# A change to a kernel

A Trainium2 kernel in raw Bass. Each change is traced through the code before it is run; then its result is given, and at the end why.

## The inputs

From the reference program:

~~~python
kernel_name = 'mk_decoder_preln_d1_seqx_r4_6592c0'
~~~

The reference program's inputs, by name, type and shape:

~~~text
x: float32 [32, 100, 256]
ctx_1024: float32 [32, 361, 256]
mask_Bx1x1xS2_if1: int32 [32, 1, 1, 361]
L0_attn_wq: float32 [1024, 256]
L0_attn_wk: float32 [1024, 256]
L0_attn_wv: float32 [1024, 256]
L0_attn_wo: float32 [256, 1024]
L0_xattn_Wq: float32 [256, 256]
L0_xattn_bq: float32 [256]
L0_xattn_Wk: float32 [256, 256]
L0_xattn_bk: float32 [256]
L0_xattn_Wv: float32 [256, 256]
L0_xattn_bv: float32 [256]
L0_xattn_Wo: float32 [256, 256]
L0_xattn_bo: float32 [256]
L0_ffn_centroids: float32 [8, 256]
L0_ffn_w1: float32 [8, 256, 1024]
L0_ffn_b1: float32 [8, 1024]
L0_ffn_w2: float32 [8, 1024, 256]
L0_ffn_b2: float32 [8, 256]
L0_ffn_gamma: float32 [8, 256]
L0_ffn_beta: float32 [8, 256]
~~~

## The kernel

This version passes the check below. Parts that the changes do not touch are left out, as marked.

~~~python
from contextlib import ExitStack
import concourse.bass as bass
from concourse import mybir
F32 = mybir.dt.float32
F32R = mybir.dt.float32r
I32 = mybir.dt.int32
U32 = mybir.dt.uint32
ALU = mybir.AluOpType
ACT = mybir.ActivationFunctionType
AX_X = mybir.AxisListType.X
B, S, D = 32, 100, 256
KD = D // 128
EPS = 1e-5
H1, HD1 = 16, 64
O1 = H1 * HD1
QUAD = 4
QUADS = B // QUAD
QT_TOK = QUAD * S
GH = 4
GB = H1 // GH
GQ = QUAD * GB
ROWS = S * O1 // HD1
NT = O1 // 128
# ... lines 24 to 26 left out
KT = [121, 121, 119]
# ... lines 28 to 32 left out
T = 256
TILES = (B * S + E * (T - 1)) // T
SLOTS = TILES * T
ROWW = D + 1
# ... lines 37 to 41 left out
def constants(nc, c):
    with nc.semaphore("pool_step") as pool_step, nc.Block() as block:
# ... lines 44 to 73 left out
def reach(eng, semaphore, value):
    if isinstance(value, int) and value <= 0:
        return
    eng.wait_ge(semaphore, value)
def at_batch(tensor, b, cols):
    if isinstance(b, int):
        return tensor[:, b, cols]
    return tensor[:, bass.ds(b, 1), cols].rearrange("p b d -> p (b d)")
def self_attention(nc, c, x, wqkT, wvT, woT, v_dram, xs):
    with ExitStack() as ctx:
        def sb(name, shape, dt=F32):
            return ctx.enter_context(nc.sbuf_tensor(name, shape, dt))
        def psum(name, shape, dt=F32):
# ... lines 87 to 92 stand in the diff
        stats = sb("stats", [S, QUAD, 6])
        mv = sb("mv", [S, QUAD, 2])
        var_eps = sb("var_eps", [S, QUAD])
        rstd = sb("rstd", [S, QUAD])
        xn = sb("xn", [S, QUAD, D])
        x_hi = sb("x_hi", [128, KD, QT_TOK], F32R)
# ... lines 99 to 107 stand in the diff
        o_norm = sb("o_norm", [S, 2, GH * HD1])
        o_hi = sb("o_hi", [128, 2, ROWS // 2], F32R)
        o_lo = sb("o_lo", [128, 2, ROWS // 2], F32R)
        ps_p = [psum(f"ps_p{i}", [128, 512]) for i in range(2)]
        ps_s = [psum(f"ps_s{i}", [128, 512]) for i in range(2)]
# ... lines 113 to 117 left out
        pool_passed = sem("pool_passed_a")
# ... lines 119 to 126 left out
        eps_added = sem("eps_added")
        rstd_ready = sem("rstd_ready")
        xn_ready = sem("xn_ready")
        filled = sem("filled")
        drained_act = sem("drained_act")
# ... lines 132 to 137 stand in the diff
        shifted_ready = sem("shifted_ready")
        probs_ready = sem("probs_ready")
        pv_ready = sem("pv_ready")
        recip_ready = sem("recip_ready")
        o_ready = sem("o_ready")
# ... lines 143 to 147 left out
        FQ, FV = KD, KD + 2 * NT
        FILLS = FV + 2 * QUAD
        def bank(f):
            return ps_s[f] if f < KD else ps_t[f % 2] if f < FQ + 2 else ps_p[f % 2]
        def values_in(r):
            return range(FV, FV + 4) if r < 0 else range(FV + 4 + 2 * r, FV + 6 + 2 * r) if r < 2 else ()
        ROUNDS = GQ // 2
        AHEAD = {ROUNDS + 1: (FQ, FQ + 1), ROUNDS + 2: (FQ + 2, FQ + 3)}
        TAIL = 3
        def batch_of(g):
            return 2 * (g // (2 * GB)) + g % 2
        def quarter_of(g):
            return g % (2 * GB) // 2
        def in_round(r):
            return (2 * r, 2 * r + 1) if 0 <= r < ROUNDS else ()
        def last_round_of_pair(r):
            return 0 <= r < ROUNDS and r % GB == GB - 1
        def spread(copy, f, a):
            t, dst = (f - FQ) // 2, (q_t if (f - FQ) % 2 == 0 else k_t)
            src = bank(f)[64 * a:64 * a + 64, 0:QT_TOK].rearrange("p (i s) -> p i s", s=S)
            for odd in range(2):
                out = dst[64 * odd:64 * odd + 64, :, :].rearrange("p i (s c) -> p i s c", c=H1)[:, :, :, 2 * t + a]
                ins = copy(out, src[:, odd::2, :])
            return ins
        def turned_part(g, a, odd):
            src = ps_ot[64 * a:64 * a + 64, 0:4 * S].rearrange("p (g w k two) -> p g w k two", g=2, w=2, two=2)
            base = quarter_of(g) * GH * S // 2
            hi, lo = (t[64 * odd:64 * odd + 64, :, base:base + GH * S // 2].rearrange(
                "p g (w a k) -> p g w a k", w=2, a=2)[:, :, :, a, :] for t in (o_hi, o_lo))
            return src[:, :, :, :, odd], hi, lo
        block = ctx.enter_context(nc.Block())
        @block.sync
        def _(sp):
            for q in range(QUADS):
# ... lines 182 to 184 left out
            sp.wait_ge(x_loaded, 16 * (QUADS - 1))
            sp.dma_start(xs.rearrange("(k p) d -> p k d", p=128),
                         c.empty[:].unsqueeze(1).to_broadcast([128, SLOTS // 128, ROWW])).then_inc(c.xs_cleared, 16)
            with sp.Fori(0, QUADS) as q:
                for pair in (0, 2):
                    for i in (pair, pair + 1):
# ... lines 191 to 197 stand in the diff
                                     v_dram[bass.ds(q * QUAD + i, 1)].rearrange(
                                         "b s n -> (b s n)").rearrange(
                                         "(h j d) -> j h d", j=S, d=HD1)).then_inc(v_loaded[i], 16)
        @block.scalar
        def _(act):
            for i, w in enumerate((wqkT[:, 0:O1], wqkT[:, O1:2 * O1], wvT, woT)):
# ... lines 204 to 208 left out
                if i >= 1:
                    act.wait_ge(w_loaded[i - 1], 16)
                    act.copy(w_hi[:, i - 1], w_stage[:, (i - 1) % 2]).then_inc(w_hi_ready, 1)
            act.wait_ge(w_loaded[3], 16)
            act.copy(w_hi[:, 3], w_stage[:, 1]).then_inc(w_hi_ready, 1)
            def leading_bits(q):
                for k in range(KD):
                    act.wait_ge(filled, q * FILLS + (k + 1))
                    act.copy(x_hi[:, k], bank(k)[:, 0:QT_TOK]).then_inc(drained_act, 1)
# ... lines 218 to 231 stand in the diff
                        if not last:
                            heads_out(q + 1, f)
                    for g in in_round(r - 1):
                        act.wait_ge(shifted_ready, q * GQ + (g + 1))
                        if g >= 2:
# ... lines 237 to 242 stand in the diff
                            act.wait_ge(y_ready, q * QUAD + 2)
                        for a in range(2):
                            for odd in range(2):
                                src, hi, _ = turned_part(g, a, odd)
                                act.copy(hi, src).then_inc(ot_copied_act, 1)
            leading_bits(0)
            for f in range(FQ, FQ + 4):
                heads_out(0, f)
            with act.Fori(0, QUADS - 1) as q:
                quad(q, False)
            quad(QUADS - 1, True)
# ... lines 254 to 259 stand in the diff
                pool.tensor_scalar(var_eps[:], mv[:, :, 1], EPS, None, ALU.add).then_inc(eps_added, 1)
                pool.wait_ge(eps_added, q + 1)
                pool.tensor_tensor(rstd[:], var_eps[:], c.minus_half[0:S, 0:QUAD], ALU.pow).then_inc(rstd_ready, 1)
            inverse_root(0)
# ... lines 264 to 278 stand in the diff
        def _(dve):
            def add_stats(q, i):
                dve.bn_stats(stats[:, i], at_batch(c.x, q * QUAD + i, slice(0, D))).then_inc(stats_ready, 1)
            def moments(q):
                dve.wait_ge(stats_ready, q * QUAD + QUAD)
                dve.sem_inc(dve_passed, 1)
# ... lines 285 to 295 left out
            def normalize(q, i):
                dve.wait_ge(rstd_ready, q + 1)
                dve.tensor_scalar(xn[:, i], at_batch(c.x, q * QUAD + i, slice(0, D)), mv[:, i, 0:1],
# ... lines 299 to 304 left out
            dve.wait_ge(x_loaded, 16 * (QUADS - 1))
            def trailing_bits(q):
                for k in range(KD):
                    dve.wait_ge(drained_act, q * FILLS + (k + 1))
                    dve.tensor_tensor(x_lo[:, k], bank(k)[:, 0:QT_TOK], x_hi[:, k].bitcast(F32),
                                      ALU.subtract).then_inc(drained_dve, 1)
            def heads_out(q, f):
                dve.wait_ge(filled, q * FILLS + (f + 1))
                spread(dve.tensor_copy, f, 1).then_inc(drained_dve, 1)
            def quad(q, last):
                for f in range(FQ + 4, FV):
                    heads_out(q, f)
                    n = f - (FQ + 4)
                    if n < QUAD and not last:
                        add_stats(q + 1, n)
                    if n == QUAD and not last:
                        moments(q + 1)
# ... lines 322 to 337 stand in the diff
                        o = ps_o[g % 2][0:S, 0:GH * (HD1 + 1)].rearrange("p (h d) -> p h d", h=GH)
                        dve.reciprocal(recip[:, g % 2], o[:, :, HD1]).then_inc(recip_ready, 1)
                        dve.wait_ge(recip_ready, q * GQ + (g + 1))
                        if g >= 2:
                            dve.wait_ge(ot_ready, q * GQ + (g - 1))
                        dve.tensor_tensor(o_norm[:, g % 2].rearrange("p (h d) -> p h d", h=GH), o[:, :, 0:HD1],
                                          recip[:, g % 2].unsqueeze(2).to_broadcast([S, GH, HD1]),
                                          ALU.mult).then_inc(o_ready, 1)
                    if r == ROUNDS and not last:
# ... lines 347 to 350 left out
                    for g in in_round(r - 3):
                        if last_round_of_pair(r - 3):
                            i = batch_of(g)
                            dve.wait_ge(y_ready, q * QUAD + (i - i % 2 + 2))
                            xb = at_batch(c.x, q * QUAD + i, slice(0, D))
                            dve.tensor_tensor(xb, ps_y[i // 2][0:S, D * (i % 2):D * (i % 2 + 1)], xb,
                                              ALU.add).then_inc(x1_ready, 1)
                    for g in in_round(r - 2)[0:1]:
                        if g == 2 * GB:
                            dve.wait_ge(y_ready, q * QUAD + 2)
                        for a in range(2):
                            dve.wait_ge(ot_copied_act, q * 2 * GQ + (2 * g + 2 * a + 2))
                            for odd in range(2):
                                src, hi, lo = turned_part(g, a, odd)
                                dve.tensor_tensor(lo, src, hi.bitcast(F32), ALU.subtract).then_inc(ot_copied_dve, 1)
# ... lines 366 to 368 left out
            with dve.Fori(0, QUADS - 1) as q:
                quad(q, False)
            quad(QUADS - 1, True)
        @block.tensor
        def _(pe):
            pe.wait_ge(ones_ready, 1)
            def turn_x(q):
                pe.wait_ge(xn_ready, q * QUAD + QUAD)
                for k in range(KD):
                    for i in range(QUAD):
                        ins = pe.transpose(bank(k)[:, S * i:S * (i + 1)], xn[:, i, 128 * k:128 * (k + 1)],
                                           c.ident[0:S, 0:S])
                    ins.then_inc(filled, 1)
            def heads_in(q, f):
                t, qk = (f - FQ) // 2, (f - FQ) % 2
                if f >= FQ + 4:
                    pe.wait_ge(drained_act, q * FILLS + (f - 1))
                    pe.wait_ge(drained_dve, q * FILLS + (f - 1))
                else:
                    pe.wait_ge(drained_dve, q * FILLS + KD)
                for k in range(KD):
                    ins = split3(pe, bank(f)[:, 0:QT_TOK], w_hi[:, qk, k, 128 * t:128 * (t + 1)],
# ... lines 391 to 393 left out
            def quad(q, last):
                for f in range(FQ + 4, FV):
                    heads_in(q, f)
                def values(f):
                    i, v = (f - FV) // 2, (f - FV) % 2
                    pe.wait_ge(drained_act, q * FILLS + (f - 1))
                    pe.wait_ge(drained_dve, q * FILLS + (f - 1))
                    if f == FV and isinstance(q, int) and q == 0:
                        pe.wait_ge(w_lo_ready, 4)
                    for k in range(KD):
                        ins = split3(pe, bank(f)[0:S, :], x_hi[:, k, S * i:S * (i + 1)],
# ... lines 405 to 407 left out
                def head(src, g, h):
                    i = batch_of(g)
                    lo, r = 64 * (i % 2), (quarter_of(g) * GH + h) * S
                    return src[lo:lo + 64, i // 2, r:r + S]
                for r in range(-1, ROUNDS + TAIL):
                    pair = in_round(r)
# ... lines 414 to 427 stand in the diff
                        pe.wait_ge(drained_act, q * FILLS + FILLS)
                        pe.wait_ge(drained_dve, q * FILLS + FILLS)
                    for g in in_round(r - 2):
                        i = batch_of(g)
                        if quarter_of(g) == 0:
                            pe.wait_ge(v_loaded[i], q * 16 + 16)
                        pe.wait_ge(probs_ready, q * GQ + (g + 1))
                        if g >= 2:
                            pe.wait_ge(o_ready, q * GQ + (g - 1))
                        for h in range(GH):
                            ins = pe.matmul(ps_o[g % 2][0:S, (HD1 + 1) * h:(HD1 + 1) * (h + 1)],
                                            probs[:, g % 2, S * h:S * (h + 1)],
                                            v_ext[:, i, quarter_of(g) * GH + h, :], start=True, stop=True)
                        ins.then_inc(pv_ready, 1)
                    if r == ROUNDS and not last:
                        pe.wait_ge(max_ready, q * GQ + GQ)
                        turn_x(q + 1)
                    if r == ROUNDS + 1 and not last:
                        pe.wait_ge(probs_ready, q * GQ + GQ)
                        for f in AHEAD[r]:
                            heads_in(q + 1, f)
                    if r == ROUNDS + 2 and not last:
                        pe.wait_ge(x1_ready, q * QUAD + 2)
                        pe.wait_ge(o_ready, q * GQ + GQ)
                        for f in AHEAD[r]:
                            heads_in(q + 1, f)
                    pair = in_round(r - 1)
                    if pair and r >= 2:
                        pe.wait_ge(probs_ready, q * GQ + 2 * (r - 1))
                    for h in range(GH):
                        for g in pair:
                            pe.matmul(ps_t[g % 2][0:S, S * h:S * (h + 1)], head(k_t, g, h), head(q_t, g, h),
                                      start=(h == 0), stop=False, skip_group_check=True)
                    for g in pair:
                        pe.wait_ge(diag_ready, q * GQ + (g + 1))
                        pe.matmul(ps_t[g % 2][0:S, 0:GH * S], c.ones_r[0:S, 0:S],
                                  diag[:, g % 2].rearrange("p h j -> p (h j)"), start=False, stop=True,
                                  skip_group_check=True).then_inc(shifted_ready, 1)
                    for g in in_round(r - 3):
                        if last_round_of_pair(r - 3):
                            i = batch_of(g)
                            pe.wait_ge(ot_copied_dve, q * 2 * GQ + 2 * (2 * (r - 3) + 2))
# ... lines 470 to 478 left out
                    for g in in_round(r - 2):
                        pe.wait_ge(o_ready, q * GQ + (g + 1))
                        if g == 0:
                            reach(pe, x1_ready, q * QUAD)
                        if g >= 2:
                            pe.wait_ge(ot_copied_dve, q * 2 * GQ + 2 * (g - g % 2))
# ... lines 485 to 492 left out
            quad(0, False)
            with pe.Fori(1, QUADS - 1) as q:
                quad(q, False)
            quad(QUADS - 1, True)
def paired(eng, emit):
    emit(0, 0, False)
    emit(1, 1, False)
    with eng.Fori(1, B // 2 - 1) as i:
# ... lines 501 to 504 left out
def row(b):
    return b if isinstance(b, int) else bass.ds(b, 1)
def cross_attention(nc, c, ctx_in, mask, maskT, wq, wk, wv, wo, bq, bk, bv, bo):
    with ExitStack() as ctx:
        def sb(name, shape, dt=F32):
            return ctx.enter_context(nc.sbuf_tensor(name, shape, dt))
        def psum(name, shape, dt=F32):
            return ctx.enter_context(nc.psum_tensor(name, shape, dt))
        def sem(name):
            return ctx.enter_context(nc.semaphore(name))
# ... lines 515 to 542 left out
        q_hi = sb("q_hi", [128, 4, S])
# ... lines 544 to 549 left out
        row_max = sb("row_max2", [S, 2, 4])
# ... lines 551 to 557 left out
        ps_s = [psum(f"psb_s{i}", [128, 512]) for i in range(2)]
# ... lines 559 to 563 left out
        pool_passed = sem("pool_passed")
# ... lines 565 to 582 left out
        drained_act = sem("drained2_act")
        drained_dve = sem("drained2_dve")
# ... lines 585 to 587 left out
        scores_ready = sem("scores2_ready")
        max_ready = sem("max2_ready")
        diag_ready = sem("diag2_ready")
# ... lines 591 to 601 left out
        C0, XT, Q0, K0, V0, FILLS = 0, 2, 3, 4, 6, 9
# ... lines 603 to 605 left out
        def bank(pp, f):
            return ps_p[(FILLS * pp + f) % 2]
        def bank_free(pe, pb, f):
            pb, f = (pb, f - 2) if f >= 2 else (pb - 1, f - 2 + FILLS)
            if f in DVE_OF:
                reach(pe, drained_dve, pb * ND + DVE_OF[f])
            else:
                reach(pe, drained_act, pb * NA + ACT_OF[f])
        block = ctx.enter_context(nc.Block())
        @block.sync
        def _(sp):
            for dst, src in ((wk_st, wk), (wv_st, wv), (wq_sb, wq), (wo_sb, wo)):
                sp.dma_start(dst[:], src.rearrange("(k p) n -> p k n", p=128)).then_inc(w_loaded, 16)
            sp.dma_start(bq_sb[:], bq).then_inc(w_loaded, 16)
            sp.dma_start(bk_sb[:], bk).then_inc(w_loaded, 16)
            sp.dma_start(bv_sb[:], bv.rearrange("(o n) -> o n", o=1).to_broadcast([KP, D])).then_inc(w_loaded, 16)
            sp.dma_start(bo_sb[:], bo.rearrange("(o n) -> o n", o=1).to_broadcast([S, D])).then_inc(w_loaded, 16)
# ... lines 623 to 625 left out
            def load(pb, p, _):
# ... lines 627 to 637 left out
                sp.dma_start(mask_i[:, p, :], m.to_broadcast([S, S2])).then_inc(mask_loaded[p], 16)
            paired(sp, load)
        @block.gpsimd
        def _(pool):
# ... lines 642 to 652 left out
            def ln_step(pb):
                pool.wait_ge(mv_ready, pb + 1)
                pool.sem_inc(pool_passed, 1)
# ... lines 656 to 658 left out
            def mask_step(pb, pp):
                pool.wait_ge(mask_loaded[pp], (pb - pp) * 8 + 16)
                pool.sem_inc(pool_passed, 1)
                pool.tensor_scalar(mask_f[:, pp], mask_i[:, pp], 0.0, NEG, ALU.is_equal,
                                   ALU.mult).then_inc(mask_ready, 1)
            def live_step(pb, pp):
                live = (key_live[:, :, pb:pb + 1] if isinstance(pb, int) else key_live[:, :, bass.ds(pb, 1)])
                pool.tensor_copy(v_ext[:, pp, :, :, HD2:HD2 + 1].rearrange("p k h o -> p k (h o)"),
                                 live.to_broadcast([KP, 3, H2])).then_inc(ones_ready, 1)
# ... lines 668 to 679 left out
            def diagonal(b, u):
                pool.wait_ge(max_ready, b * H2 + 4 * (u + 1))
                reach(pool, shifted_ready, b * 12 + 3 * (u - 1))
                pool.tensor_tensor(diag[:, u % 2], c.neg_ident[0:S, 0:S].unsqueeze(1).to_broadcast([S, 4, S]),
                                   row_max[:, u % 2].unsqueeze(2).to_broadcast([S, 4, S]),
                                   ALU.mult).then_inc(diag_ready, 1)
# ... lines 686 to 709 left out
        def _(act):
            act.wait_ge(w_loaded, 16 * 8)
            act.copy(wk_hi[:], wk_st[:]).then_inc(w_hi_ready, 1)
            act.copy(wv_hi[:], wv_st[:]).then_inc(w_hi_ready, 1)
            act.wait_ge(key_mask_ready, 2)
            def context(pb, pp):
                for k in range(KD):
                    act.wait_ge(filled, pb * FILLS + (k + 1))
                    act.copy(c_hi[:, k, 0:S2], bank(pp, k)[:, 0:S2]).then_inc(drained_act, 1)
            def x_turned(pb, pp):
                act.wait_ge(filled, pb * FILLS + (XT + 1))
                act.copy(x_t[:], bank(pp, XT)[:, 0:KD * S]).then_inc(drained_act, 1)
            def queries(pb, pp):
                act.wait_ge(filled, pb * FILLS + (Q0 + 1))
# ... lines 724 to 727 left out
                ins.then_inc(drained_act, 1)
            def keys(pb, pp, groups):
                for g in groups:
                    act.wait_ge(filled, pb * FILLS + (K0 + g + 1))
# ... lines 732 to 734 left out
                    ins.then_inc(drained_act, 1)
            def exps(b, u, kt):
# ... lines 737 to 740 left out
                act.sem_inc(act_passed, 1)
# ... lines 742 to 744 left out
            def raw_out(b):
                act.wait_ge(pv_ready, b * 4 + 4)
                act.copy(o_raw[:], ps_o[:, 0:4 * S]).then_inc(raw_copied, 1)
            def turned_out(b):
                act.wait_ge(ot_ready, b + 1)
                act.copy(o_t[:], ps_f[:, 0:KD * S]).then_inc(ot_copied, 1)
# ... lines 751 to 781 left out
        def _(dve):
# ... lines 783 to 785 left out
            def norm_stats(pb):
                dve.bn_stats(stats[:], at_batch(c.x, pb, slice(0, D))).then_inc(stats_ready, 1)
                dve.wait_ge(stats_ready, pb + 1)
                dve.sem_inc(dve_passed, 1)
                dve.bn_aggr(mv[:], stats[:]).then_inc(mv_ready, 1)
            def normalize(pb):
                dve.wait_ge(rstd_ready, pb + 1)
                dve.tensor_scalar(xn[:], at_batch(c.x, pb, slice(0, D)), mv[:, 0:1], rstd[:], ALU.subtract,
                                  ALU.mult).then_inc(xn_ready, 1)
            def context(pb, pp):
                for k in range(KD):
                    dve.wait_ge(drained_act, pb * NA + ACT_OF[k])
                    dve.tensor_tensor(c_lo[:, k, 0:S2], bank(pp, k)[:, 0:S2], c_hi[:, k, 0:S2].bitcast(F32),
                                      ALU.subtract).then_inc(drained_dve, 1)
            def queries(pb, pp):
                dve.wait_ge(drained_act, pb * NA + ACT_OF[Q0])
                reach(dve, qd_ready, 6 * pb)
                natural = q_b[:].rearrange("p (g s) -> p g s", g=KD)
                for a in range(2):
                    for half in range(2):
                        ins = dve.tensor_copy(q_hi[64 * half:64 * half + 64, a::2, :].bitcast(F32R),
# ... lines 807 to 809 left out
                for a in range(2):
                    rows = slice(64 * a, 64 * a + 64)
                    ins = dve.tensor_tensor(q_lo[rows], natural[rows], q_hi[rows, a::2, :], ALU.subtract)
                ins.then_inc(q_split, 1)
            def keys(pb, pp, groups):
                for g in groups:
                    dve.wait_ge(drained_act, pb * NA + ACT_OF[K0 + g])
                    for a in range(2):
                        rows, others, u = slice(64 * a, 64 * a + 64), slice(64 - 64 * a, 128 - 64 * a), 2 * g + a
                        ins = dve.scalar_tensor_tensor(out=k_both[others, pp, u], in0=bank(pp, K0 + g)[rows, 0:S2E],
                                                       scalar=bk_sb[rows, g:g + 1],
                                                       in1=k_both[rows, pp, u].bitcast(F32),
                                                       op0=ALU.add, op1=ALU.subtract)
                    ins.then_inc(drained_dve, 1)
            def values(pb, pp):
                for kt in range(3):
                    dve.wait_ge(filled, pb * FILLS + (V0 + kt + 1))
                    n = KT[kt]
                    dve.tensor_tensor(v_ext[0:n, pp, kt, :, 0:HD2],
                                      bank(pp, V0 + kt)[0:n, 0:D].rearrange("p (h d) -> p h d", h=H2),
                                      bv_sb[0:n, :].rearrange("p (h d) -> p h d", h=H2),
                                      ALU.add).then_inc(drained_dve, 1)
            def maximum(b, p, h):
                if h == 0:
                    dve.wait_ge(mask_ready, b + 1)
                if h % 4 == 0:
                    reach(dve, diag_ready, b * 4 + (h // 4 - 1))
                dve.wait_ge(scores_ready, b * H2 + (h + 1))
                dve.sem_inc(dve_passed, 1)
                dve.tensor_tensor_reduce(masked[:, h % 2], ps_s[h % 2][0:S, 0:S2], mask_f[:, p], 1.0, -3.0e38,
                                         ALU.add, ALU.max,
                                         row_max[:, (h // 4) % 2, h % 4:h % 4 + 1]).then_inc(max_ready, 1)
# ... lines 842 to 844 left out
            def quotients(b):
# ... lines 846 to 849 left out
                dve.tensor_tensor(o_norm[:].rearrange("p (h d) -> p h d", h=H2), o[:, :, 0:HD2],
                                  recip[:].unsqueeze(2).to_broadcast([S, H2, HD2]), ALU.mult).then_inc(o_ready, 1)
            def residual(b):
                dve.wait_ge(y_ready, b + 1)
                dve.wait_ge(bo_added, b + 1)
                xb = at_batch(c.x, b, slice(0, D))
                dve.tensor_tensor(xb, ps_f[0:S, 0:D], xb, ALU.add).then_inc(x2_ready, 1)
            def route_stats(b):
                dve.wait_ge(x2_ready, b + 1)
                stats = (c.route_stats[:, b] if isinstance(b, int)
                         else c.route_stats[:, bass.ds(b, 1), :].rearrange("p b s -> p (b s)"))
                dve.bn_stats(stats, at_batch(c.x, b, slice(0, D)))
# ... lines 862 to 865 left out
            queries(0, 0)
            keys(0, 0, range(KD))
            values(0, 0)
            maxima(0, 0, 0, 5)
            def step(b, p, last):
# ... lines 871 to 878 stand in the diff
                    context(b + 1, 1 - p)
                maxima(b, p, 8, 11)
                if not last:
                    queries(b + 1, 1 - p)
                maxima(b, p, 11, 13)
                if not first:
                    quotients(b - 1)
                for g in range(KD):
                    maximum(b, p, 13 + g)
                    if not last:
                        keys(b + 1, 1 - p, [g])
# ... lines 890 to 895 stand in the diff
                if not last:
                    maximum(b + 1, 1 - p, 4)
            paired(dve, step)
            quotients(B - 1)
            residual(B - 1)
            route_stats(B - 2)
            route_stats(B - 1)
        @block.tensor
        def _(pe):
# ... lines 905 to 908 left out
            def context(pb, pp):
                reach(pe, ctx_loaded[pp], (pb - pp) * 16 + 32)
                for k in range(KD):
                    bank_free(pe, pb, C0 + k)
                    for kt in range(3):
                        ins = pe.transpose(bank(pp, k)[:, KT0[kt]:KT0[kt] + KT[kt]],
# ... lines 915 to 917 left out
            def turn_x(pb, pp):
                bank_free(pe, pb, XT)
                pe.wait_ge(xn_ready, pb + 1)
                for k in range(KD):
                    ins = pe.transpose(bank(pp, XT)[:, S * k:S * (k + 1)], xn[:, 128 * k:128 * (k + 1)],
                                       c.ident[0:S, 0:S])
                ins.then_inc(filled, 1)
            def queries(pb, pp):
                bank_free(pe, pb, Q0)
                pe.wait_ge(drained_act, pb * NA + ACT_OF[XT])
                for g in range(KD):
                    for k in range(KD):
                        ins = pe.matmul(bank(pp, Q0)[:, S * g:S * (g + 1)], wq_sb[:, k, 128 * g:128 * (g + 1)],
                                        x_t[:, S * k:S * (k + 1)], start=(k == 0), stop=(k == KD - 1))
                ins.then_inc(filled, 1)
            def keys(pb, pp):
                pe.wait_ge(drained_dve, pb * ND + DVE_OF[1])
                for g in range(KD):
                    bank_free(pe, pb, K0 + g)
                    for k in range(KD):
                        cols = slice(128 * g, 128 * (g + 1))
                        ins = split3(pe, bank(pp, K0 + g)[:, 0:S2E], wk_hi[:, k, cols], wk_lo[:, k, cols],
                                     c_hi[:, k], c_lo[:, k], k == 0, k == KD - 1)
                    ins.then_inc(filled, 1)
            def values(pb, pp):
                for kt in range(3):
                    bank_free(pe, pb, V0 + kt)
                    rows = slice(KT0[kt], KT0[kt] + KT[kt])
                    for k in range(KD):
                        ins = split3(pe, bank(pp, V0 + kt)[0:KT[kt], 0:D], c_hi[:, k, rows], c_lo[:, k, rows],
                                     wv_hi[:, k], wv_lo[:, k], k == 0, k == KD - 1)
                    ins.then_inc(filled, 1)
            def scores(b, p, h):
                if h % HG == 0:
                    pe.wait_ge(drained_dve, b * ND + DVE_OF[K0 + h // HG])
                    pe.wait_ge(qd_ready, 6 * b + 3 * (h // HG) + 3)
                reach(pe, max_ready, b * H2 + (h - 1))
                pe.matmul(ps_s[h % 2][0:S, 0:S2E], qd_hi[:, p, h // 4, h % 4, :], k_both[:, p, h // 4],
                          start=True, stop=True).then_inc(scores_ready, 1)
            def shifted(b, p, u, kt):
                i, n = 3 * u + kt, KT[kt]
                reach(pe, probs_ready, b * 12 + (i - 1))
                rows, half = slice(KT0[kt], KT0[kt] + n), slice(64 * (u % 2), 64 * (u % 2) + 64)
                out = ps_t[i % 2][0:n, 0:4 * S]
                pe.matmul(out, k_both[half, p, u, rows], qd_lo[half, p, u // 2].rearrange("p h s -> p (h s)"),
                          start=True, stop=False)
                pe.matmul(out, k_both[:, p, u, rows], qd_hi[:, p, u].rearrange("p h s -> p (h s)"),
                          start=False, stop=False)
                if kt == 0:
                    pe.wait_ge(diag_ready, b * 4 + (u + 1))
                pe.matmul(out, c.ones_r[0:S, 0:n], diag[:, u % 2].rearrange("p h s -> p (h s)"),
                          start=False, stop=True).then_inc(shifted_ready, 1)
            def weighted(b, p, u):
                if u == 0:
                    reach(pe, raw_copied, b)
                    pe.wait_ge(drained_dve, b * ND + ND)
# ... lines 974 to 1067 left out
    def sb(name, shape):
        return ctx.enter_context(nc.sbuf_tensor(name, shape, F32))
# ... lines 1070 to 1086 left out
def route(nc, c, centT, xs, w1, w2, gamma, beta, b1, b2, centroids):
    with ExitStack() as ctx:
        def sb(name, shape, dt=F32):
            return ctx.enter_context(nc.sbuf_tensor(name, shape, dt))
        def psum(name, shape, dt=F32):
            return ctx.enter_context(nc.psum_tensor(name, shape, dt))
        def sem(name):
            return ctx.enter_context(nc.semaphore(name))
# ... lines 1095 to 1142 left out
        def _(sp):
            sp.dma_start(cent[:], centT.rearrange("(k p) e -> p k e", p=128)).then_inc(cent_loaded, 16)
            for dst, src in ((c.gam, gamma), (c.bet, beta), (c.b1_sb, b1)):
                sp.dma_start(dst[:], src).then_inc(c.tables, 16)
# ... lines 1147 to 1215 left out
        def _(dve):
            for b in range(B):
                dve.bn_aggr(mv[:, b], c.route_stats[:, b]).then_inc(mv_ready, 1)
# ... lines 1219 to 1243 left out
            dve.wait_ge(aff_copied, QUADS)
# ... lines 1245 to 1253 left out
            src, step, k = totals, 1, 0
            while step < B:
# ... lines 1256 to 1258 left out
                src, step, k = dst, 2 * step, k + 1
# ... lines 1260 to 1281 left out
def experts(nc, c, xs, w1, w2, out):
    with ExitStack() as ctx:
        def sb(name, shape, dt=F32):
            return ctx.enter_context(nc.sbuf_tensor(name, shape, dt))
        def psum(name, shape, dt=F32):
            return ctx.enter_context(nc.psum_tensor(name, shape, dt))
        def sem(name):
            return ctx.enter_context(nc.semaphore(name))
        NH = T // 128
        rows = sb("rows", [128, 2, NH, ROWW])
# ... lines 1292 to 1312 left out
        pool_passed = sem("pool_passed4")
# ... lines 1314 to 1345 left out
        def _(sp):
            def load_rows(j, p):
                reach(sp, xf_ready, j - 1)
                reach(sp, token_ready, j - 1)
                src = xs[j * T:(j + 1) * T, :] if isinstance(j, int) else xs[bass.ds(j * T, T), :]
                sp.dma_start(rows[:, p], src.rearrange("(t r) d -> r t d", r=128)).then_inc(rows_loaded[p], 16)
# ... lines 1352 to 1361 left out
        def _(pool):
            def inverse_root(n):
                pool.wait_ge(mv_ready, n * NH + NH)
                pool.sem_inc(pool_passed, 1)
# ... lines 1366 to 1368 left out
            def prepare(j, p):
# ... lines 1370 to 1372 left out
                pool.tensor_tensor(xf[:, p], rows[:, p, :, 0:D], feats[:], ALU.add).then_inc(xf_ready, 1)
                inverse_root(j * 2 + 1)
            def finish(j, p):
                for t in range(NH):
                    pool.wait_ge(res_ready, NH * j + (t + 1))
                    pool.sem_inc(pool_passed, 1)
# ... lines 1379 to 1391 left out
        def _(act):
            act.wait_ge(c.tables, 16 * 5)
            def prepare(j, p):
                e = expert_of(act, c, j)
                act.wait_ge(turned, j + 1)
                act.sem_inc(act_passed, 1)
# ... lines 1398 to 1404 left out
            def step(j, p, last):
                e = expert_of(act, c, j)
                for f in range(0, NF, 2):
# ... lines 1408 to 1410 left out
                    act.sem_inc(act_passed, 1)
# ... lines 1412 to 1417 left out
        def _(dve):
            dve.wait_ge(c.tables, 16 * 5)
            def moments(n, src):
                for t in range(NH):
                    dve.bn_stats(stats[:, t], src[:, t, 0:D]).then_inc(stats_ready, 1)
                dve.wait_ge(stats_ready, n * NH + NH)
                dve.sem_inc(dve_passed, 1)
# ... lines 1425 to 1436 left out
            def again(j, p):
                normalize(j * 2, feats, rows[:, p], feats_ready)
                dve.wait_ge(feats_ready, j + 1)
                dve.sem_inc(dve_passed, 1)
# ... lines 1441 to 1444 left out
            def weigh(j, p):
# ... lines 1446 to 1450 left out
                dve.tensor_reduce(z[:], prod[:], AX_X, ALU.add).then_inc(z_ready, 1)
# ... lines 1452 to 1454 left out
                dve.tensor_copy(token[:, p], rows[:, p, :, D]).then_inc(token_ready, 1)
# ... lines 1456 to 1523 left out
def build(nc, ins, out):
    c = Shared()
    with ExitStack() as ctx:
        def sb(name, shape, dt=F32):
            return ctx.enter_context(nc.sbuf_tensor(name, shape, dt))
# ... lines 1529 to 1533 left out
        c.before = sb("before", [S, S])
        c.head_of_8 = sb("head_of_8", [128, HG])
        c.head_of = sb("head_of", [128, 4])
        c.route_stats = sb("route_stats", [S, B, 6])
        c.minus_half = sb("minus_half", [128, B])
        v_dram = nc.dram_tensor("v_rows", (B, S, O1), F32, kind="Internal").ap()
        xs = nc.dram_tensor("routed_rows", (SLOTS, ROWW), F32, kind="Internal").ap()
# ... lines 1541 to 1584 left out
    arrays, ins = {}, {}
# ... lines 1586 to 1588 left out
        ins[name] = nc.dram_tensor(f"in_{name}", v.shape, _mybir.dt.from_np(v.dtype), kind="ExternalInput").ap()
# ... lines 1590 to 1593 left out
~~~

## The check

Each version is built for the chip and then run in the instruction-level simulator with its race detector on. The run must end, and the outputs must be finite and agree with the reference within bounds. A version can fail by a data race, a semaphore race, a deadlock, NaN or inf, wrong values, a read of memory that it has not written, or a refusal by the build. The simulator fills memory that was never written with NaN and refuses most reads of bytes that still belong to an earlier tile. The race detector takes semaphore waits and drains, with what follows from them, as order. Queue order serves between TensorE's matmuls and transposes, except in the row-tile case below; on another engine it does not order a compute instruction's write after an earlier compute instruction's read, whatever the distance. It also counts as data races, when nothing orders them, two engines on one PSUM bank and 32-partition quadrant, reads included; two matmuls from different row tiles of one tiling mode into one bank and quadrant; and two Pool instructions in which different Q7 cores both read or both write the same 16 partitions, the cores being counted from each operand's start partition. A wait on an engine's compute instruction covers its earlier compute instructions. Most reads of SBUF or PSUM bytes last written under another tensor's name are refused, padding included.

## Change 1, to the kernel above

~~~diff
--- before.py
+++ after.py
@@ -87,6 +87,7 @@
             return ctx.enter_context(nc.psum_tensor(name, shape, dt))
         def sem(name):
             return ctx.enter_context(nc.semaphore(name))
+        PAD = 256 - 2 * S
         w_stage = sb("w_stage", [128, 2, KD, O1])
         w_hi = sb("w_hi", [128, 4, KD, O1], F32R)
         w_lo = sb("w_lo", [128, 4, KD, O1], F32R)
@@ -99,9 +100,11 @@
         x_lo = sb("x_lo", [128, KD, QT_TOK], F32R)
         q_t = sb("q_t", [128, 2, ROWS])
         k_t = sb("k_t", [128, 2, ROWS])
-        v_tok = sb("v_tok", [S, QUAD, O1])
+        v_tok = sb("v_tok", [S, 2, O1])
         v_ext = sb("v_ext", [S, QUAD, H1, HD1 + 1])
-        row_max = sb("row_max", [S, 2, GH])
+        q_hi = sb("q_hi1", [128, 2, GH * S], F32R)
+        k_pair = sb("k_pair", [128, 2, GH * 2 * S + PAD], F32R)
+        row_max = sb("row_max", [S, 2, 2, GH])
         diag = sb("diag", [S, 2, GH, S], F32R)
         probs = sb("probs", [S, 2, GH * S])
         recip = sb("recip", [S, 2, GH])
@@ -132,6 +135,9 @@
         drained_dve = sem("drained_dve")
         v_stored = [sem(f"v_stored{i}") for i in range(QUAD)]
         v_loaded = [sem(f"v_loaded{i}") for i in range(QUAD)]
+        pairs_cleared = sem("pairs_cleared")
+        q_hi_ready = sem("q_hi_ready")
+        k_pair_ready = sem("k_pair_ready")
         scores_ready = sem("scores_ready")
         max_ready = sem("max_ready")
         diag_ready = sem("diag_ready")
@@ -191,7 +197,7 @@
                         sp.wait_ge(drained_act, q * FILLS + (FV + 2 * i + 2))
                         sp.wait_ge(drained_dve, q * FILLS + (FV + 2 * i + 2))
                         sp.dma_start(v_dram[bass.ds(q * QUAD + i, 1)].rearrange("b s n -> s (b n)"),
-                                     v_tok[:, i, :]).then_inc(v_stored[i], 16)
+                                     v_tok[:, i % 2, :]).then_inc(v_stored[i], 16)
                     for i in (pair, pair + 1):
                         sp.wait_ge(v_stored[i], q * 16 + 16)
                         sp.dma_start(v_ext[:, i, :, 0:HD1],
@@ -218,14 +224,25 @@
             def heads_out(q, f):
                 act.wait_ge(filled, q * FILLS + (f + 1))
                 spread(act.copy, f, 0).then_inc(drained_act, 1)
+            def round_queries(q, r):
+                if r >= 2:
+                    act.wait_ge(scores_ready, q * GQ + 2 * (r - 1))
+                act.copy(q_hi[:, r % 2], q_t[:, r // GB, GH * S * (r % GB):GH * S * (r % GB + 1)]
+                         ).then_inc(q_hi_ready, 1)
             def quad(q, last):
                 for f in range(FQ + 4, FV):
                     heads_out(q, f)
+                act.wait_ge(drained_act, q * FILLS + FV)
+                act.wait_ge(drained_dve, q * FILLS + FV)
+                round_queries(q, 0)
+                round_queries(q, 1)
                 for r in range(-1, ROUNDS + TAIL):
                     for f in values_in(r):
                         i, v = (f - FV) // 2, (f - FV) % 2
                         act.wait_ge(filled, q * FILLS + (f + 1))
-                        act.copy(v_tok[0:64, i, 512 * v:512 * (v + 1)], bank(f)[0:64, :]).then_inc(drained_act, 1)
+                        if i >= 2:
+                            act.wait_ge(v_stored[i - 2], q * 16 + 16)
+                        act.copy(v_tok[0:64, i % 2, 512 * v:512 * (v + 1)], bank(f)[0:64, :]).then_inc(drained_act, 1)
                     if r == ROUNDS and not last:
                         leading_bits(q + 1)
                     for f in AHEAD.get(r, ()):
@@ -237,6 +254,8 @@
                             act.wait_ge(pv_ready, q * GQ + (g - 1))
                         act.activation(probs[:, g % 2], ps_t[g % 2][0:S, 0:GH * S], ACT.Exp,
                                        scale=HD1 ** -0.5).then_inc(probs_ready, 1)
+                    if 0 <= r < ROUNDS - 2:
+                        round_queries(q, r + 2)
                     for g in in_round(r - 2)[0:1]:
                         act.wait_ge(ot_ready, q * GQ + (g + 2))
                         if g == 2 * GB:
@@ -254,6 +273,17 @@
         @block.gpsimd
         def _(pool):
             pool.memset(v_ext[:, :, :, HD1:HD1 + 1], 1.0).then_inc(ones_ready, 1)
+            pool.memset(k_pair[:].bitcast(F32), 0.0).then_inc(pairs_cleared, 1)
+            def round_keys(q, r):
+                if r >= 2:
+                    pool.wait_ge(scores_ready, q * GQ + 2 * (r - 1))
+                for a in range(2):
+                    pool.sem_inc(pool_passed, 1)
+                    rows = slice(64 * a, 64 * a + 64)
+                    out = k_pair[rows, r % 2, 0:GH * 2 * S].rearrange("p (h g j) -> p h g j", h=GH, g=2)[:, :, a, :]
+                    src = k_t[rows, r // GB, GH * S * (r % GB):GH * S * (r % GB + 1)]
+                    pool.tensor_copy(out, src.rearrange("p (h j) -> p h j", h=GH)).then_inc(k_pair_ready, 1)
+                    pool.wait_ge(k_pair_ready, q * 2 * ROUNDS + 2 * r + a + 1)
             def inverse_root(q):
                 pool.wait_ge(mv_ready, q * QUAD + QUAD)
                 pool.sem_inc(pool_passed, 1)
@@ -264,15 +294,24 @@
             def quad(q, last):
                 if not last:
                     inverse_root(q + 1)
+                pool.wait_ge(drained_act, q * FILLS + FV)
+                pool.wait_ge(drained_dve, q * FILLS + FV)
+                if isinstance(q, int) and q == 0:
+                    pool.wait_ge(pairs_cleared, 1)
+                round_keys(q, 0)
+                round_keys(q, 1)
                 for g in range(GQ):
-                    pool.wait_ge(max_ready, q * GQ + (g + 1))
+                    pool.wait_ge(max_ready, q * GQ + (g - g % 2 + 2))
                     if g >= 2:
                         pool.wait_ge(shifted_ready, q * GQ + (g - 1))
                     pool.tensor_tensor(diag[:, g % 2],
                                        c.neg_ident[0:S, 0:S].unsqueeze(1).to_broadcast([S, GH, S]),
-                                       row_max[:, g % 2].unsqueeze(2).to_broadcast([S, GH, S]),
+                                       row_max[:, g // 2 % 2, g % 2].unsqueeze(2).to_broadcast([S, GH, S]),
                                        ALU.mult).then_inc(diag_ready, 1)
-            with pool.Fori(0, QUADS - 1) as q:
+                    if g % 2 == 1 and g // 2 + 2 < ROUNDS:
+                        round_keys(q, g // 2 + 2)
+            quad(0, False)
+            with pool.Fori(1, QUADS - 1) as q:
                 quad(q, False)
             quad(QUADS - 1, True)
         @block.vector
@@ -322,16 +361,19 @@
                     if FV - QUAD <= f and not last:
                         normalize(q + 1, f - (FV - QUAD))
                 for r in range(-1, ROUNDS + TAIL):
-                    for g in in_round(r):
+                    for n, g in enumerate(in_round(r)):
                         dve.wait_ge(scores_ready, q * GQ + (g + 1))
-                        if g >= 2:
-                            dve.wait_ge(diag_ready, q * GQ + (g - 1))
-                        dve.reduce_max(row_max[:, g % 2], ps_s[g % 2][0:S, 0:GH * S].rearrange(
-                            "p (h j) -> p h j", h=GH), AX_X).then_inc(max_ready, 1)
+                        if r >= 2:
+                            dve.wait_ge(diag_ready, q * GQ + 2 * (r - 1))
+                        dve.reduce_max(row_max[:, r % 2, :, 2 * n:2 * n + 2].rearrange("p g h -> p h g"),
+                                       ps_s[n][0:S, :].rearrange("p (h j) -> p h j", h=2)[:, :, 0:2 * S].rearrange(
+                                           "p h (g j) -> p h g j", g=2), AX_X).then_inc(max_ready, 1)
                     for f in values_in(r):
                         i, v = (f - FV) // 2, (f - FV) % 2
                         dve.wait_ge(filled, q * FILLS + (f + 1))
-                        dve.tensor_copy(v_tok[64:S, i, 512 * v:512 * (v + 1)],
+                        if i >= 2:
+                            dve.wait_ge(v_stored[i - 2], q * 16 + 16)
+                        dve.tensor_copy(v_tok[64:S, i % 2, 512 * v:512 * (v + 1)],
                                         bank(f)[64:S, :]).then_inc(drained_dve, 1)
                     for g in in_round(r - 2):
                         dve.wait_ge(pv_ready, q * GQ + (g + 1))
@@ -414,14 +456,17 @@
                     if r == 0:
                         pe.wait_ge(drained_act, q * FILLS + FV)
                         pe.wait_ge(drained_dve, q * FILLS + FV)
-                    if pair and r >= 1:
-                        pe.wait_ge(max_ready, q * GQ + 2 * r)
-                    for h in range(GH):
-                        for g in pair:
-                            ins = pe.matmul(ps_s[g % 2][0:S, S * h:S * (h + 1)], head(q_t, g, h), head(k_t, g, h),
-                                            start=True, stop=True)
-                            if h == GH - 1:
-                                ins.then_inc(scores_ready, 1)
+                    if pair:
+                        pe.wait_ge(q_hi_ready, q * ROUNDS + (r + 1))
+                        pe.wait_ge(k_pair_ready, q * 2 * ROUNDS + 2 * (r + 1))
+                        reach(pe, max_ready, q * GQ + 2 * r)
+                    for h in range(GH if pair else 0):
+                        n = h // 2
+                        ins = pe.matmul(ps_s[n][0:S, 256 * (h % 2):256 * (h % 2 + 1)],
+                                        q_hi[:, r % 2, S * h:S * (h + 1)],
+                                        k_pair[:, r % 2, 2 * S * h:2 * S * h + 2 * S + PAD], start=True, stop=True)
+                        if h % 2 == 1:
+                            ins.then_inc(scores_ready, 1)
                     for f in values_in(r):
                         values(f)
                     if r == 2:
@@ -871,8 +916,6 @@
                 first = isinstance(b, int) and b == 0
                 if not last:
                     norm_stats(b + 1)
-                if not (isinstance(b, int) and b < 2):
-                    route_stats(b - 2)
                 maxima(b, p, 5, 8)
                 if not last:
                     normalize(b + 1)
@@ -890,6 +933,9 @@
                 maximum(b, p, 15)
                 if not last:
                     values(b + 1, 1 - p)
+                if not (isinstance(b, int) and b < 2):
+                    route_stats(b - 2)
+                if not last:
                     maxima(b + 1, 1 - p, 0, 4)
                 if not first:
                     residual(b - 1)
~~~

### Trace

1. Hunks in order.
 - PAD = 56.
 - v_tok shrinks from 4 slots to 2. New q_hi ("q_hi1", [128,2,400] F32R) and k_pair ([128,2,856] F32R). row_max becomes [S,2,2,GH].
 - Three new semaphores: pairs_cleared, q_hi_ready, k_pair_ready.
 - SP stores from v_tok[:, i % 2].
 - ACT gains round_queries and v_stored waits.
 - Pool gains a k_pair memset, round_keys, a peeled quad 0 and a wider max_ready wait.
 - DVE reduces two heads by two batches per bank, and gains v_stored waits.
 - PE scores become K=128, N=256 matmuls into ps_s[0] and ps_s[1].
 - Cross attention moves route_stats(b - 2) later in the step.

2. Constants: QUADS=8, GQ=16, ROUNDS=8, FQ=2, FV=18, FILLS=26, ROWS=1600, SBUF row of k_pair slot 4·200+56=856.

3. Space. Self attention, bytes per partition: w_stage, w_hi, w_lo 81920; stats to rstd 160; xn 4096; x_hi, x_lo 6400; q_t, k_t 25600; v_tok 8192; v_ext 16640; q_hi 3200; k_pair 6848; row_max 64; diag, probs 6400; recip 32; o_norm 2048; o_hi, o_lo 12800. The sum is 174400. Of the shared part, c.x at 32896 (B·ROWW·4) gives 207296. c.empty 1028, four 512-byte constants, before 400, route_stats 768, minus_half 128 and the small head maps bring it near 211,700. The Trainium skill gives about 208 KiB usable, that is 212,992. The declarations at 1529 to 1533 are left out, so the total is not exact. The visible net growth is 10080+32−8192... row_max goes from 32 to 64 bytes, so +1888 bytes. No overflow is shown, but the margin is thin.

4. Does the packed score match the old one? Round r holds g=2r and 2r+1, with batch 2(r//4)+g%2, so i%2=g%2, i//2=r//4 and quarter=r%4. Old head rows are 64·(g%2) and columns (4(r%4)+h)·100. round_queries copies q_t[:, r//4, 400(r%4):+400], the same span on both halves. round_keys puts half a at columns 200h+100a, and the other half there stays zero from the memset. So column 200h+100a+j is the batch-a score. For h=3 the read is 600:856, ending exactly at the slot end; its last 56 columns are the memset pad. For smaller h the extra 56 columns are the next head's keys, already written and never reduced.

5. PSUM. Heads 0, 1 go to ps_s[0] columns 0:256 and 256:512, heads 2, 3 to ps_s[1]. Each has start and stop set, so a second bit clear in the same bank loses no partial sum. Data outside the output is kept: the skill's PSUM page says first_mm clears bits, not data. All matmuls use K=128, so different row tiles do not meet in ps_s. The DVE view takes 0:200 of each 256, all written.

6. row_max. `row_max[:, r % 2, :, 2 * n:2 * n + 2].rearrange("p g h -> p h g")` matches the input order h, g. Pool reads `row_max[:, g // 2 % 2, g % 2]`, four heads of one batch, after max_ready 16q+2(r+1), both reductions. For r=2 DVE waits diag_ready 16q+2, so round 0's readers are finished; for r=7 it waits 12, rounds 0 to 5. Slots 0 and 1 of the next quad follow pv_ready, which follows probs, shifted and diag. Ordered.

7. ps_s reuse. PE waits max_ready 16q+2r before round r; for q=0, r=0 `reach` returns, and the r==0 drained waits free ps_s from the x transposes. turn_x(q+1) waits 16q+16. These cover both banks.

8. q_hi. ACT waits its own drained_act and drained_dve at 26q+18 before reading q_t, so both halves have landed. Rounds 0 and 1 are made before the loop, 2 to 7 at r=0 to 5: eight per quad, matching q·8+r+1. Round r reuses the slot after scores_ready 16q+2(r−1), rounds up to r−2. Could the next quad's heads_out overwrite q_t while ACT still reads? PE waited q_hi_ready 8q+8 before score round 7, then max_ready, then turn_x and heads_in fill; heads_out waits `filled`. The write is behind a semaphore chain, not only queue order.

9. k_pair. Sixteen increments per quad match `q * 2 * ROUNDS + 2 * (r + 1)`. k_t is protected by the same chain through PE. The pad and zero blocks are ordered by pairs_cleared, waited in the peeled quad 0; later quads write only the same blocks.

10. Pool cores. The copy on partitions 64:128 uses cores 0 to 3, while diag, starting at 0, uses cores 4 to 6 on 64:100. Is diag finished before the a=1 copy? The a=0 copy lies between, and `pool.wait_ge(k_pair_ready, ... + a + 1)` on it covers earlier Pool instructions, diag included. The wait after a=1 holds back the next diag or inverse_root. The a=0 copy and diag use the same cores on 0:64. The question closes with that wait.

11. Progress. Pool runs inverse_root(q+1) before its drained waits, so DVE normalize can pass and finish heads_out. PE round r needs q_hi from ACT trip r−2 and k_pair after diag round r−2. That diag needs max r−2 and shifted r−3, both issued by PE in trip r−2. ACT in trip r waits scores r, issued before the shifted r−1 it has just consumed. No cycle.

12. v_tok. i=2 at r=0 waits v_stored[0] ≥16q+16 in ACT and DVE; SP issues that store after drained counts 26q+20, which are reached at r=−1. i=3 likewise with v_stored[1]. In the next quad slots 0 and 1 were read by stores 2 and 3; SP waited for those before v_loaded[2] and [3], which PE waits for before its later fills. The counts are full 16s, with one store in flight per semaphore.

13. route_stats. At step b it needs x2_ready b−1, from residual(b−2) in step b−1. It keeps its own wait and still precedes residual(b−1). `if not last` is repeated for maxima, so step 31 skips only that. Nothing printed between the old and new places reads its output or writes c.x of batch b−2.

14. Legality. Pool touches only SBUF; the F32R writes are ACT and Pool conversions, and diag is already F32R written by Pool. The zeros go in through a float32 view of the same tensor; the Trainium skill does not say that a builder objects to this, and zero needs no rounding. The coarser scores only set the shift, which cancels in the softmax; exact products are still formed in ps_t.

15. Weighing. The riskiest access is the Pool copy at partition 64 beside diag, closed by the k_pair_ready wait. The remaining doubt is the thin SBUF margin and the bitcast memset. The forecast is a pass.

Verdict before the run: it passes the check (chance of passing: 82 in 100).

### Result

The version passed the check.

## Why change 1 passed

A near version failed with a data race:

~~~text
RaceCondition: Serialization hazard (Pool instruction with Q7 core 0 reading SBUF partitions 64-79 then Pool instruction with Q7 core 4 reading SBUF partitions 64-79): the earlier instruction is Pool instruction #29 and engine Pool is only synchronized with Pool instructions through #27 when the current instruction issues; two Q7 cores both reading, or both writing, the same 16 SBUF partitions at the same time can corrupt data and hang the Pool engine (seen on trn2 hardware). Make the Pool engine wait for the earlier instruction's completion before it issues the current one.
Earlier instruction:
[cut]
~~~

From that version to this one:

~~~diff
--- before.py
+++ after.py
@@ -278,10 +278,11 @@
                 if r >= 2:
                     pool.wait_ge(scores_ready, q * GQ + 2 * (r - 1))
-                pool.sem_inc(pool_passed, 1)
                 for a in range(2):
+                    pool.sem_inc(pool_passed, 1)
                     rows = slice(64 * a, 64 * a + 64)
                     out = k_pair[rows, r % 2, 0:GH * 2 * S].rearrange("p (h g j) -> p h g j", h=GH, g=2)[:, :, a, :]
                     src = k_t[rows, r // GB, GH * S * (r % GB):GH * S * (r % GB + 1)]
                     pool.tensor_copy(out, src.rearrange("p (h j) -> p h j", h=GH)).then_inc(k_pair_ready, 1)
+                    pool.wait_ge(k_pair_ready, q * 2 * ROUNDS + 2 * r + a + 1)
             def inverse_root(q):
                 pool.wait_ge(mv_ready, q * QUAD + QUAD)
~~~

The place most easily broken is the Pool queue, where copies starting at partition 64 stand beside instructions starting at 0. In `round_keys` the `a=1` copy gives core 0 partitions 64-79; `diag`, on `0:S`, gives them to core 4. Queue order on Pool does not hold the second back: the Trainium skill's GPSIMD page says consecutive Pool instructions are no barrier between cores, and the check counts two cores reading the same 16 partitions.

The added `pool.wait_ge(k_pair_ready, q * 2 * ROUNDS + 2 * r + a + 1)` orders both sides. On the `a=0` copy it covers earlier Pool work before `a=1` issues; on the `a=1` copy it finishes that copy before the next `diag`.

The near version lacked this wait. There the first `diag` waits `max_ready` 2, and that chain reaches back through PE's `k_pair_ready` 2, which covers round 0's copies only; round 1's were already queued. That fits "synchronized ... through #27" with #29 unfinished: likely #29 is round 1's `a=1` copy and the later instruction the first `diag`, since the pair is cut from the message. The same hunk also moves `sem_inc(pool_passed, 1)` into the loop; the wait alone supplies the completion order. Only simulator results are given; a chip run is not run.

The trace in hindsight. The forecast was right, and step 10 decided it: it named the partition-64 copy beside `diag`, both core maps, and the wait that closes both sides.

Step 3 is false in one expression: "10080+32−8192". New q_hi and k_pair are 3200+6848=10048; with 32 for row_max that is 10080, so the sum is 10048+32−8192=1888. The printed expression comes to 1920 because it counts row_max twice; the conclusion of 1888 stands. Step 11 also misstates one engine: `max_ready` for round r−2 comes from DVE's `reduce_max`, and PE issues in trip r−2 only the scores that it reduces; the argument for progress is unchanged.

Step 3's total near 211,700 also rested on left-out declarations for c.empty and the constants. The pass settles that the space fits and that the build accepts the zero memset through `k_pair[:].bitcast(F32)`, the two doubts of step 15.

To carry over. When a change adds Pool compute instructions whose operands start at partition 64 beside others that start at 0, map cores to partitions for each neighbour, and require a completion wait or an explicit drain between any two in which different cores both read, or both write, the same 16 partitions. A wait elsewhere that reaches Pool through another engine may cover only the earlier round's copies.
